# A change to a kernel

A Trainium2 kernel in raw Bass for eight cores. Each change is traced through the code before it is run; then its result is given, and at the end why.

## The inputs

From the reference program:

~~~python
kernel_name = 'mk_macaron_d2_jaxref_r4_f19e78'
~~~

The reference program's inputs, by name, type and shape, before any split over the cores:

~~~text
L0_attn_x: float32 [2, 2048, 256]
L0_attn_q_w: float32 [256, 256]
L0_attn_k_w: float32 [256, 256]
L0_attn_v_w: float32 [256, 256]
L0_attn_Wq: float32 [16, 16, 16]
L0_attn_Wk: float32 [16, 16, 16]
L0_attn_g_w: float32 [256, 256]
L0_attn_g_b: float32 [256]
L0_attn_base_decay_logits: float32 [16, 16]
L0_attn_out_w: float32 [256, 256]
L0_attn_out_b: float32 [256]
L0_attn_ln_g: float32 [256]
L0_attn_ln_b: float32 [256]
L0_ffn_Win: float32 [256, 64]
L0_ffn_bin_: float32 [64]
L0_ffn_W1: float32 [64, 16]
L0_ffn_b1: float32 [64, 16]
L0_ffn_W2: float32 [64, 16]
L0_ffn_b2: float32 [64]
L0_ffn_Wout: float32 [64, 256]
L0_ffn_bout: float32 [256]
L1_attn_Wq: float32 [256, 256]
L1_attn_Wk: float32 [256, 256]
L1_attn_Wv: float32 [256, 256]
L1_attn_Wo: float32 [256, 256]
L1_attn_bo: float32 [256]
L1_ffn_wqkv: float32 [2, 256, 1536]
L1_ffn_q_scale: float32 [2, 64]
L1_ffn_k_scale: float32 [2, 64]
L1_ffn_wo: float32 [2, 512, 256]
L1_ffn_ln_g: float32 [2, 256]
L1_ffn_ln_b: float32 [2, 256]
L1_ffn_w1: float32 [2, 256, 1364]
L1_ffn_b1: float32 [2, 1364]
L1_ffn_w2: float32 [2, 682, 256]
L1_ffn_b2: float32 [2, 256]
~~~

## The kernel

This version passes the check below. Parts that the changes do not touch are left out, as marked.

~~~python
from contextlib import ExitStack
import numpy as np
import concourse.bass as bass
from concourse import mybir
ACT = mybir.ActivationFunctionType
ALU = mybir.AluOpType
AX_X = mybir.AxisListType.X
F32 = mybir.dt.float32
BF16 = mybir.dt.bfloat16
F32R = mybir.dt.float32r
I32 = mybir.dt.int32
P = 128
NCORES = 8
BATCHES = 2
B, T, D = 1, 2048, 256
NT = B * T // P
WT = T // P
KD = D // P
G = 4
GT = G * P
NG = NT // G
# ... lines 22 to 30 left out
def pipeline(units, unroll, stages, each_step=None):
    def program(eng):
        last_lag = max(lag for lag, _ in stages)
        for n in range(units + last_lag):
            for lag, stage in stages:
                if 0 <= n - lag < units:
                    stage(n - lag, (n - lag) % unroll)
            if each_step:
                each_step(n)
    return program
def after_first(n):
    return n > 0
def wait_reuse(eng, sem, unit, depth, per=1):
    if unit >= depth:
        eng.wait_ge(sem, (unit - (depth - 1)) * per)
# ... lines 46 to 49 left out
class Sems:
    phases = 0
    def __init__(self, nc):
        self.nc, self.made = nc, []
        Sems.phases += 1
# ... lines 55 to 58 left out
    def close(self):
        self.nc.clear_and_free_semaphores(self.made)
        self.nc.all_engine_barrier()
class LnBuffers:
    def __init__(self, sb, name, g=G):
        self.g = g
        self.parts = sb(f"{name}_ln_parts", [P, 2, g, 6])
        self.mean_var = sb(f"{name}_ln_mv", [P, 2, g, 2])
        self.var_eps = sb(f"{name}_ln_ve", [P, 2, g])
        self.rstd = sb(f"{name}_ln_rstd", [P, 2, g])
class LnSems:
    def __init__(self, S, name="ln"):
        self.parts, self.mean_var, self.var_eps, self.rstd = (
            S(f"{name}_{x}") for x in ("parts", "mean_var", "var_eps", "rstd"))
def ln_stats(nc, dve, b, s, x, n, p):
    for j in range(b.g):
        at = (n * b.g + j) * D
        nc.vector.bn_stats(b.parts[:, p, j, :], x[:, at:at + D]).then_inc(s.parts, 1)
    dve.wait_ge(s.parts, n * b.g + b.g)
    for j in range(b.g):
        nc.vector.bn_aggr(b.mean_var[:, p, j, :], b.parts[:, p, j, :]).then_inc(s.mean_var, 1)
def ln_scale(nc, pool, b, s, consts, n, p, count=None, g=None):
    g = g or b.g
    pool.wait_ge(s.mean_var, count or n * g + g)
    nc.gpsimd.tensor_tensor(b.var_eps[:, p, 0:g], b.mean_var[:, p, 0:g, 1], consts[:, 1, 0:g], ALU.add).then_inc(s.var_eps, 1)
    pool.wait_ge(s.var_eps, n + 1)
    nc.gpsimd.tensor_tensor(b.rstd[:, p, 0:g], b.var_eps[:, p, 0:g], consts[:, 0, 0:g], ALU.pow).then_inc(s.rstd, 1)
def ln_apply(nc, dve, b, s, x, z, n, p, z_ready, slot=None):
    dve.wait_ge(s.rstd, n + 1)
    for j in range(b.g):
        at = (n * b.g + j) * D
        nc.vector.tensor_scalar(z[:, p if slot is None else slot, j, :], x[:, at:at + D], b.mean_var[:, p, j, 0:1],
                                b.rstd[:, p, j:j + 1], ALU.subtract, ALU.mult).then_inc(z_ready, 1)
class KanWeights:
# ... lines 93 to 109 stand in the diff
        self.bias_high = sb_early("bias_high", [NF, D], F32R)
        self.copies = ((self.win[:, :, 0:NF], w["win"]), (self.win[:, :, NF:P], w["win"]),
                       (self.cols[:, :], w["cols"]), (self.wout[0:NF, :], w["wout"]), (self.wout[NF:P, :], w["wout"]),
                       (self.bout[:, :], w["bout"].to_broadcast([NF, D])))
    def load(self, eng, loaded):
        for to, src in self.copies:
            eng.dma_start(to, src).then_inc(loaded, 16)
def token_wise_kan(nc, x, ident, kan, consts, arrived=None, loaded=None, inner=None, prefetch=None):
    NF, HID, ON_PE = kan.NF, kan.HID, kan.ON_PE
# ... lines 119 to 140 stand in the diff
        def first_use(n):
            return loaded is not None and n == 0
        with nc.Block() as block:
            @block.sync
            def _(sp):
                if prefetch:
                    prefetch(sp)
            @block.gpsimd
            def _(pool):
                if enter:
                    enter.clear()
                if loaded is not None:
# ... lines 153 to 159 stand in the diff
                def prepare(n, p):
# ... lines 161 to 166 stand in the diff
                                            ALU.mult).then_inc(rows_ready, 1)
                    dve.wait_ge(arrived[NG], 16)
                    for i in range(ON_PE):
                        nc.vector.tensor_scalar(kan.diagonal[:, i, :], ident[:, :], w2c[:, i:i + 1], None,
                                                ALU.mult).then_inc(diagonal_ready, 1)
                def out_bias(n, p):
                    if not first_use(n):
                        return
                    dve.wait_ge(bias_summed, 1)
                    nc.vector.tensor_tensor(kan.bias_row[:, :], ps_o[0:NF, 1, 0:D], kan.bout[:, :], ALU.add).then_inc(bias_made, 1)
                    dve.wait_ge(bias_high, 3)
# ... lines 178 to 188 stand in the diff
                            dve.wait_ge(g_begun, n + 1)
                        else:
# ... lines 191 to 196 stand in the diff
                        xs = x[:, ds(n * (G * D) + j * 2 * D, 2 * D)]
                        nc.vector.scalar_tensor_tensor(xs, ps_o[:, j, :], 0.5, xs, ALU.mult,
                                                       ALU.add).then_inc(x_done, 1)
                def statistics(n, p):
                    if arrived:
                        dve.wait_ge(arrived[n], 16)
                    ln_stats(nc, dve, ln, stats, x, n, p)
# ... lines 204 to 218 stand in the diff
                            act.wait_ge(col_ready, 1)
                        act.wait_ge(s_done, n + 1)
                        for i in range(first, last):
                            if i < ON_PE:
                                wait_reuse(act, g_begun, n, 1)
                            else:
                                if after_first(n):
                                    act.wait_ge(g_step, (n - 1) * STEPS + i - ON_PE + 1)
                            nc.scalar.activation(h[:, i, :], ps_s[:, p, :], ACT.Relu, bias=kan.bias[:, i:i + 1],
                                                 scale=w1c[:, i:i + 1]).then_inc(relu_done, 1)
                    return stage
                def cut_bias(n, p):
                    if not first_use(n):
                        return
                    act.wait_ge(bias_made, 1)
                    act.wait_ge(cleared, 3)
# ... lines 235 to 248 stand in the diff
                            last = nc.tensor.transpose(ps_t[:, k, j * P:(j + 1) * P],
                                                       z[:, p, j, k * P:(k + 1) * P], ident[:, :])
                    last.then_inc(z_turned, 1)
                def sum_bias(n, p):
# ... lines 253 to 268 stand in the diff
                    if n >= 2:
                        pe.wait_ge(g_step, (n - 2) * STEPS + 1)
                    for i in range(ON_PE):
                        pe.wait_ge(relu_done, n * HID + i + 1)
                        last = nc.tensor.matmul(ps_g[:, p, :], kan.diagonal[:, i, :], h[:, i, :],
                                                start=(i == 0), stop=(i == ON_PE - 1))
                    last.then_inc(g_begun, 1)
                def outwards(n, p):
# ... lines 277 to 291 stand in the diff
        S.close()
class MemoryWeights:
    LOADS = 9
    def __init__(self, nc, c, w, ident):
        sb = lambda name, shape, dt=F32: c.enter_context(nc.sbuf_tensor("mem_" + name, shape, dt))
        self.rope = w["rope"]
        self.proj = sb("proj", [P, KD, 4, D])
        self.rank = sb("rank", [P, 8, P])
        self.cols = sb("cols", [P, 4 + 2 * B])
        self.ident = ident
        self.own = sb("own", [P, 32])
        self.causal = sb("causal", [P, P], I32)
        self.out_w = sb("out_w", [P, 2, D])
        self.rows = sb("rows", [P, 3, D])
        self.copies = [(self.proj[:, :, :, :], w["proj"]), (self.rank[:, :, :], w["rank"]), (self.cols[:, :], w["cols"]),
                       (self.own[:, :], w["own"]), (self.causal[:, :], w["causal"]), (self.out_w[:, :, :], w["out_w"])] + [
                       (self.rows[:, i, :], w[name].to_broadcast([P, D])) for i, name in enumerate(("out_b", "ln_g", "ln_b"))]
    def load(self, eng, loaded):
        for to, src in self.copies:
            eng.dma_start(to, src).then_inc(loaded, 16)
CL, SL = 32, 8
CT, TILES, STATES = P // CL, T // P, 16
DECAY_MIN = 1e-8
def decay_memory(nc, x, ident, consts, w, loaded, W):
    DH = 16
    with ExitStack() as c:
        sb = lambda name, shape, dt=F32: c.enter_context(nc.sbuf_tensor("mem_" + name, shape, dt))
# ... lines 319 to 322 left out
        z = sb("z", [P, NG, G, D])
# ... lines 324 to 331 left out
        with ExitStack() as c2:
            sb2 = lambda name, shape, dt=F32: c2.enter_context(nc.sbuf_tensor("mem_" + name, shape, dt))
            ps = lambda name, n: c2.enter_context(nc.psum_tensor("mem_" + name, [P, n, 512], F32))
            rank, cols = w.rank, w.cols
            proj_cut = [sb2(f"proj_{part}", [P, KD, 4, D], F32R) for part in ("high", "low")]
            rope = sb2("rope", [P, 2, 2, GT])
            ln = LnBuffers(sb2, "mem")
            zT = [sb2(f"zT_{part}", [P, 2, KD, GT], F32R) for part in ("high", "low")]
# ... lines 340 to 342 left out
            ps_t, ps_q, ps_r, ps_v, = ps("pt", KD), ps("pq", 2), ps("pr", 2), ps("pv", 2)
# ... lines 344 to 348 left out
            stats = LnSems(S)
            z_ready, z_turned, zT_high, zT_low = S("z_ready"), S("z_turned"), S("zT_high"), S("zT_low")
            qk_done, roped, rank_done, rank_out = S("qk_done"), S("roped"), S("rank_done"), S("rank_out")
            gv_done, gate_ready, v_copied = S("gv_done"), S("gate_ready"), S("v_copied")
            with nc.Block() as block:
                @block.sync
                def _(sp):
                    def load_rope(n, p):
                        wait_reuse(sp, roped, n, 2, 8)
                        at = n % (NG // B)
                        sp.dma_start(rope[:, p, :, :], w.rope[:, :, ds(at * GT, GT)]).then_inc(rope_in[p], 16)
# ... lines 360 to 362 left out
                def _(pool):
                    def add_biases(n, p):
                        row = lambda i: w.rows[:, i, :].unsqueeze(1).to_broadcast([P, G, D])
                        pool.wait_ge(z_ready, n * G + G)
                        xs = x[:, n * G * D:(n + 1) * G * D].rearrange("p (g d) -> p g d", d=D)
                        nc.gpsimd.tensor_tensor(xs, xs, row(2), ALU.add).then_inc(x_biased, 1)
                        pool.wait_ge(z_turned, n + 1)
# ... lines 370 to 377 left out
                    def tables(n, p):
# ... lines 379 to 386 left out
                        for e in range(2):
                            for i in range(SL):
                                src = powers[:, :, i - half] if i >= half else inverse[:, :, half - 1 - i]
                                nc.gpsimd.tensor_scalar(tq[:, :, e, i], src, cols[:, 2 + 2 * B + e:3 + 2 * B + e], None,
                                                        ALU.mult).then_inc(tables_step, 1)
                    pool.wait_ge(loaded, 16 * w.LOADS)
# ... lines 393 to 397 left out
                def _(act):
                    act.wait_ge(loaded, 16 * w.LOADS)
                    for k in range(KD):
                        nc.scalar.activation(proj_cut[0][:, k, :, :], w.proj[:, k, :, :], ACT.Identity).then_inc(proj_high, 1)
                    nc.scalar.activation(decay[:, :], cols[:, 2:2 + 2 * B], ACT.Sigmoid).then_inc(decay_a, 1)
                    def turned(n, p):
                        wait_reuse(act, gv_done, n, 2, 4)
                        act.wait_ge(z_turned, n + 1)
                        for k in range(KD):
                            nc.scalar.activation(zT[0][:, p, k, :], ps_t[:, k, :], ACT.Identity).then_inc(zT_high, 1)
                    def gates(n, p):
                        for hf in range(2):
                            act.wait_ge(gv_done, n * 4 + hf + 1)
                            wait_reuse(act, rank_out, n, 1, 4)
                            nc.scalar.activation(gate[:, hf, :], ps_v[:, hf, :], ACT.Sigmoid,
                                                 bias=cols[:, hf:hf + 1]).then_inc(gate_ready, 1)
                        for i in range(2):
                            act.wait_ge(gv_done, n * 4 + i + 3)
                            nc.scalar.activation(v_tok[:, n * G + 2 * i:n * G + 2 * i + 2, :].rearrange("p t d -> p (t d)"),
                                                 ps_v[:, i, :], ACT.Identity).then_inc(v_copied, 1)
                    pipeline(NG, 2, [(2, turned), (3, gates)])(act)
                @block.vector
                def _(dve):
                    def normalise(n, p):
                        ln_apply(nc, dve, ln, stats, x, z, n, p, z_ready, n)
                    def cut_proj(n, p):
                        for k in range(KD if n == 0 else 0):
                            dve.wait_ge(proj_high, k + 1)
                            nc.vector.tensor_tensor(proj_cut[1][:, k, :, :], w.proj[:, k, :, :], proj_cut[0][:, k, :, :],
                                                    ALU.subtract).then_inc(proj_low, 1)
                    def cut_z(n, p):
                        for k in range(KD):
                            dve.wait_ge(zT_high, n * KD + k + 1)
                            nc.vector.tensor_tensor(zT[1][:, p, k, :], ps_t[:, k, :], zT[0][:, p, k, :],
                                                    ALU.subtract).then_inc(zT_low, 1)
                    def turn_qk(m):
                        def stage(n, p):
# ... lines 435 to 438 left out
                            for cs in range(2):
                                nc.vector.tensor_tensor(qc[:, m, cs, :], ps_q[:, m % 2, :], rope[:, p, cs, :],
                                                        ALU.mult).then_inc(roped, 1)
                        return stage
                    def ranks(m):
                        def stage(n, p):
# ... lines 445 to 449 left out
                            else:
                                dve.wait_ge(gate_ready, n * 2 + 2)
                                nc.vector.scalar_tensor_tensor(k_g[:, ds(n * GT + hf * B * T, GT)], ps_r[:, m % 2, :],
                                                               DH ** -0.5, gate[:, hf, :], ALU.mult,
                                                               ALU.mult).then_inc(rank_out, 1)
# ... lines 455 to 531 left out
def turn_group(nc, ps_t, z, ident, p, g=G):
# ... lines 533 to 536 left out
def memory_scan(nc, W, q_r, k_g, v_tok, tables, zeroed, w, y):
# ... lines 538 to 540 left out
    with ExitStack() as c:
        sb = lambda name, shape, dt=F32: c.enter_context(nc.sbuf_tensor("scan_" + name, shape, dt))
# ... lines 543 to 547 left out
        ps_a = [c.enter_context(nc.psum_tensor(f"scan_pa{g}", [P, HALVES, 2, P], F32)) for g in range(4)]
        ps_t = c.enter_context(nc.psum_tensor("scan_pt", [P, 512], F32))
        ps_u = c.enter_context(nc.psum_tensor("scan_pu", [P, 512], F32))
        ps_y = c.enter_context(nc.psum_tensor("scan_py", [P, 2, 512], F32))
        S = Sems(nc)
        q_ready, k_ready, qh_ready, v_ready, vb_ready = (S(x) for x in ("q_ready", "k_ready", "qh_ready", "v_ready", "vb_ready"))
        turned, kT_ready, a_done, a_out, u_done, u_ready = (
# ... lines 555 to 558 left out
        with nc.Block() as block:
# ... lines 560 to 564 left out
            def _(pool):
# ... lines 566 to 583 left out
                def part_v(n, p):
                    for e in range(2):
                        cols = lambda a: a.rearrange("p (g e d) -> p g e d", e=2, d=16)[:, :, e, :]
# ... lines 587 to 646 left out
            def _(pe):
# ... lines 648 to 675 left out
                def outputs(n, p):
# ... lines 677 to 683 left out
                    for h in range(HALVES):
# ... lines 685 to 689 left out
                        for ch in range(CT):
                            for g in range(4):
                                rows = slice(32 * g, 32 * g + 32)
                                cols = slice(h * P + ch * CL, h * P + (ch + 1) * CL)
# ... lines 694 to 699 left out
def memory_out(nc, x, consts, y, z, w):
    g, BANKS = 2, 4
    ng = NT // g
    with ExitStack() as c:
        sb = lambda name, shape, dt=F32: c.enter_context(nc.sbuf_tensor("mo_" + name, shape, dt))
        ln = LnBuffers(sb, "mo", g)
        hres = sb("hres", [P, 3, g * D])
        t2 = sb("t2", [P, 2, g, D])
        ps_o = c.enter_context(nc.psum_tensor("mo_po", [P, BANKS, g * D], F32))
        S = Sems(nc)
        out_done, h_done, t2_done, x_done = (S(name) for name in ("out_done", "h_done", "t2_done", "x_done"))
        s = LnSems(S)
        with nc.Block() as block:
# ... lines 713 to 727 left out
            def _(dve):
# ... lines 729 to 734 left out
                def stats(n, p):
# ... lines 736 to 759 left out
IN = HL * DL
MT = 6
# ... lines 762 to 764 left out
class Groups:
    def __init__(self, size):
        self.size = size
        self.before = [sum(size[:n]) for n in range(len(size) + 1)]
        self.halves = [(many + 1) // 2 for many in size]
        self.halves_before = [sum(self.halves[:n]) for n in range(len(size) + 1)]
        self.of_tile = [n for n, many in enumerate(size) for _ in range(many)]
def local_transformer(nc, x, inner, ident, consts, w, W, masks, nt, skip, sizes, store, stored, again):
    groups = Groups(sizes)
    with ExitStack() as c:
        late = c.enter_context(nc.sbuf_tensor(f"late_{Sems.phases}", [P, (nt - skip) * P], F32))
# ... lines 776 to 787 left out
class LateNorm:
    def __init__(self, nc, sb, S, inner, late, shifted, consts, first, groups):
        self.nc, self.inner, self.late, self.shifted, self.consts = nc, inner, late, shifted, consts
        self.first, self.groups = first, groups
        g = max(groups.size)
        self.parts = sb("parts", [P, 2, g, 12])
        self.ln = LnBuffers(sb, "mlp", g)
        self.s = LnSems(S)
    def sides(self, n, j):
        tile = self.groups.before[n] + j
        at = tile_at(self.first + tile)
        return self.inner[:, at:at + P], self.late[:, tile * P:(tile + 1) * P]
    def stats(self, dve, n, p):
# ... lines 801 to 810 left out
class EnterInner:
    def __init__(self, nc, sb, S, x, inner, consts, g):
        self.nc, self.x, self.inner, self.consts, self.g = nc, x, inner, consts, g
        self.ln = LnBuffers(sb, "in", g)
        self.minus_mean = sb("in_minus_mean", [P, 2, g])
        self.shift = sb("in_shift", [P, 2, g])
        self.s = LnSems(S, "in_ln")
        self.neg_done, self.shift_ready, self.z_done = S("in_neg_done"), S("in_shift_ready"), S("in_z_done")
    def clear(self):
        self.nc.gpsimd.memset(self.inner[:, 0:D], 0.0)
    def stats(self, dve, n, p):
        wait_reuse(dve, self.shift_ready, n, 2)
        ln_stats(self.nc, dve, self.ln, self.s, self.x, n, p)
    def scale(self, pool, n, p):
        nc, ln, g = self.nc, self.ln, self.g
# ... lines 826 to 841 left out
    own, before = n % 3, (n - 1) % 3
    return min(own, before), max(own, before), 2 if n == 0 else 0 if own < before else 1
class WeightLoad:
    COLS, RING = 512, 3
    def __init__(self, nc, S, stage, tag, matrices, steps):
        self.nc, self.stage, self.pieces = nc, stage, []
        for high, low, src in matrices:
            for a in range(0, src.shape[1], self.COLS):
                b = a + self.COLS
                self.pieces.append((high[:, a:b], low[:, a:b], src[:, a:b]))
        self.per_step = -(-len(self.pieces) // steps)
        self.arrived = [S(f"{tag}_in{i}") for i in range(self.RING)]
        self.high_ready, self.low_ready = S(f"{tag}_high"), S(f"{tag}_low")
# ... lines 855 to 861 left out
    def high(self, act, n):
        for i, r, high, _, _ in self.of_step(n):
            act.wait_ge(self.arrived[r], i // self.RING * 16 + 16)
            self.nc.scalar.activation(high, self.stage[:, r, :], ACT.Identity).then_inc(self.high_ready, 1)
    def low(self, dve, n):
        for i, r, high, low, _ in self.of_step(n):
# ... lines 868 to 870 left out
        for i, r, high, low, _ in self.of_step(n):
# ... lines 872 to 875 left out
class LocalWeights:
    def __init__(self, nc, c, w):
        self.nc, self.c, self.w = nc, c, w
    def two(self, name, cols):
        return [self.c.enter_context(self.nc.sbuf_tensor(f"lw_{name}_{part}", [P, cols], F32R, side="right"))
                for part in ("high", "low")]
    def place_attention(self):
        self.stage = self.c.enter_context(
            self.nc.sbuf_tensor("lw_stage", [P, WeightLoad.RING, WeightLoad.COLS], F32, side="right"))
# ... lines 885 to 895 left out
def window_attention(nc, inner, ident, consts, w, W, layer, masks, first, nt, skip, late, shifted, groups, norm):
# ... lines 897 to 900 left out
    with ExitStack() as c:
        sb = lambda name, shape, dt=F32: c.enter_context(nc.sbuf_tensor(tag + name, shape, dt))
# ... lines 903 to 906 left out
        hT = [sb(f"hT_{part}", [P, 4, KD, P + 4], F32R) for part in ("high", "low")]
# ... lines 908 to 914 left out
        turned = sb("turned", [P, 2, IN])
        qk = sb("qk", [P, 2, 2, IN])
        v = sb("v", [P, 4, IN])
        qT = [sb(f"qT_{part}", [P, 4, P], F32R) for part in ("high", "low")]
        kT = [sb(f"kT_{part}", [P, 4, 3, P], F32R) for part in ("high", "low")]
# ... lines 920 to 925 left out
        oT = [sb(f"oT_{part}", [P, 4, P], F32R) for part in ("high", "low")]
        ps = lambda name: c.enter_context(nc.psum_tensor(tag + name, [P, 512], F32))
        ps_qk = [ps("ps_q"), ps("ps_k")]
        ps_s = [ps("ps_s0"), ps("ps_s1")]
        ps_p = [ps("ps_p0"), ps("ps_p1")]
        ps_hv = ps("ps_hv")
        ps_o = ps("ps_o")
        S = Sems(nc)
        load = W.mlp(S, layer, nt - 1)
        table_arrived = [S(f"table_in{i}") for i in range(3)]
        loaded, cleared, table_ready = S("loaded"), S("cleared"), S("table_ready")
# ... lines 937 to 942 left out
        s_done, max_done, nmx_ready, exp_done = S("s_done"), S("max_done"), S("nmx_ready"), S("exp_done")
# ... lines 944 to 953 left out
        with nc.Block() as block:
# ... lines 955 to 1069 left out
            def _(dve):
# ... lines 1071 to 1111 left out
                def cut_qk(n, u):
                    for i, part in enumerate((qT, kT)):
                        high, low = (a[:, :, :] if i == 0 else a[:, :, n % 3, :] for a in part)
# ... lines 1115 to 1146 left out
                def residual(n, u):
# ... lines 1148 to 1157 left out
            def _(pe):
# ... lines 1159 to 1192 left out
                def scores(half):
                    def stage(n, u):
# ... lines 1195 to 1200 left out
                        low, high, _ = key_slots(n)
# ... lines 1202 to 1223 left out
                def weigh(*js):
                    def stage(n, u):
# ... lines 1226 to 1228 left out
                        low, high, _ = key_slots(n)
# ... lines 1230 to 1255 left out
PARTS_OF = ((0, 0), (0, 1), (1, 0))
def add_products(nc, out, pairs):
    for i, (lhs, rhs) in enumerate(pairs):
        last = nc.tensor.matmul(out, lhs, rhs, start=(i == 0), stop=(i == len(pairs) - 1))
    return last
def gated_mlp(nc, inner, ident, consts, w, W, layer, following, first, groups, late, norm, finish):
# ... lines 1262 to 1264 left out
    HID = 682
    LAST, A_ROW = HID - (MT - 1) * P, P // 2
    RING = MT + MT // 2
    tag = f"gm{Sems.phases}_"
    with ExitStack() as c:
        sb = lambda name, shape, dt=F32: c.enter_context(nc.sbuf_tensor(tag + name, shape, dt))
        ps = lambda name, n: c.enter_context(nc.psum_tensor(tag + "ps_" + name, [P, n, 512], F32))
        w1 = [part[:, :].rearrange("p (k m) -> p k m", k=KD) for part in W.w1]
        w2 = W.w2
        cols = sb("cols", [P, 2 * KD + 2 * MT])
        z = sb("z", [P, 2, g, D])
        zT = sb("zT", [P, KD, gt])
        zT_cut = [sb(f"zT_{part}", [P, 2, KD, gt], F32R) for part in ("high", "low")]
# ... lines 1278 to 1280 left out
        u_cut = [sb(f"u_{part}", [P, RING, gt], F32R) for part in ("high", "low")]
        ps_t, ps_g, ps_a, ps_o = ps("t", KD), ps("g", 2), ps("a", 2), ps("o", half)
        S = Sems(nc)
# ... lines 1284 to 1287 left out
        z_ready, z_turned, zT_ready = S("z_ready"), S("z_turned"), S("zT_ready")
        g_done, a_done, gelu_ready, u_ready = S("g_done"), S("a_done"), S("gelu_ready"), S("u_ready")
        out_done, inner_done = S("out_done"), S("inner_done")
        ring = lambda n, m: (n * MT + m) % RING
        u_slot = lambda m: m % 3 if m < MT - 1 else 3
        at = lambda n, j: tile_at(first + groups.before[n] + j)
        with nc.Block() as block:
# ... lines 1295 to 1314 left out
            def _(dve):
                dve.wait_ge(ones_set, 1)
                def cut_z(n, p):
                    for k in range(KD):
                        dve.wait_ge(z_high, n * KD + k + 1)
                        nc.vector.tensor_tensor(zT_cut[1][:, p, k, 0:width(n)], zT[:, k, 0:width(n)], zT_cut[0][:, p, k, 0:width(n)],
                                                ALU.subtract).then_inc(z_low, 1)
                def stats(n, p):
                    if n:
                        norm.stats(dve, n, p)
                def normalise(n, p):
                    wait_reuse(dve, z_turned, n, 2)
                    dve.wait_ge(norm.s.rstd, n + 1)
                    for j in range(groups.size[n]):
                        for i, side in enumerate(norm.sides(n, j)):
                            nc.vector.tensor_scalar(z[:, p, j, i * P:i * P + P], side,
                                                    norm.ln.mean_var[:, p, j, 0:1], norm.ln.rstd[:, p, j:j + 1],
                                                    ALU.subtract, ALU.mult).then_inc(z_ready, 1)
# ... lines 1333 to 1356 left out
                def residual(n, p):
# ... lines 1358 to 1372 left out
            def _(act):
                act.wait_ge(cols_in, 16)
                nc.scalar.activation(gelu_table[:, :], consts[:, 0, 0:1], ACT.Gelu)
                def turned(n, p):
# ... lines 1377 to 1441 left out
CUTS = 2
# ... lines 1443 to 1445 left out
class FullWeights:
    def __init__(self, nc, c):
        self.wo = c.enter_context(nc.sbuf_tensor("full_wo", [P, KD, D], F32))
        self.bo = c.enter_context(nc.sbuf_tensor("full_bo", [P, D], F32))
def attention_inputs(nc, x, x_own, ident, consts, w, q_parts, k_parts, v_all, x_dram, x_stored, own, full, wo_in):
# ... lines 1451 to 1453 left out
    before = [sum(tiles[:u]) for u in range(units + 1)]
# ... lines 1455 to 1458 left out
    with ExitStack() as c:
        sb = lambda name, shape, dt=F32: c.enter_context(nc.sbuf_tensor("ai_" + name, shape, dt))
        ps = lambda name, n: c.enter_context(nc.psum_tensor("ai_ps_" + name, [P, n, 512], F32))
        wp = sb("wp", [P, KD, 3, D])
        ln = LnBuffers(sb, "ai", G)
        z = sb("z", [P, 2, G, D])
        zT = sb("zT", [P, KD, before[units] * P])
        parts = sb("parts", [P, 2, 2, CUTS, GT], F32R)
        ps_t, ps_q, ps_v = ps("t", KD), ps("q", 4), ps("v", 2)
        S = Sems(nc)
        loaded, rows_in, gathered, s = S("loaded"), S("rows_in"), S("gathered"), LnSems(S)
        z_ready, z_turned, zT_ready = S("z_ready"), S("z_turned"), S("zT_ready")
# ... lines 1471 to 1477 left out
        with nc.Block() as block:
# ... lines 1479 to 1509 left out
            def _(act):
                def turned(u, p):
# ... lines 1512 to 1533 left out
            def _(dve):
                def statistics(u, p):
# ... lines 1536 to 1542 left out
                def normalise(u, p):
                    wait_reuse(dve, z_turned, u, 2)
                    dve.wait_ge(s.rstd, u + 1)
                    for j in range(tiles[u]):
                        nc.vector.tensor_scalar(z[:, p, j, :], source(u, j), ln.mean_var[:, p, j, 0:1],
                                                ln.rstd[:, p, j:j + 1], ALU.subtract, ALU.mult).then_inc(z_ready, 1)
                def cut(u, p):
                    for m in range(2):
                        at = u * 2 + m
                        dve.wait_ge(top_ready, at + 1)
                        top, low = (parts[:, p, m, i, 0:width(u)] for i in range(CUTS))
# ... lines 1554 to 1594 left out
def attention_heads(nc, ident, q_parts, k_parts, v_all, o_all):
    COLS = 512
    KC = T // COLS
    QH = QN // 2
# ... lines 1599 to 1601 left out
    RING = PM * QN // COLS
    EXP_ROWS, MAX_ROWS = slice(0, DEPTH_S + CUTS), slice(UPPER, UPPER + DEPTH_S)
    with ExitStack() as c:
        sb = lambda name, shape, dt=F32: c.enter_context(nc.sbuf_tensor("ah_" + name, shape, dt))
# ... lines 1606 to 1618 left out
        ps_s = [c.enter_context(nc.psum_tensor(f"ah_ps_s{i}", [P, COLS], F32)) for i in range(3)]
        ps_o = c.enter_context(nc.psum_tensor("ah_ps_o", [P, COLS], F32))
        S = Sems(nc)
# ... lines 1622 to 1625 left out
        s_done, p_ready, pv_done, num_ready = (S(y) for y in ("s_done", "p_ready", "pv_done", "num_ready"))
# ... lines 1627 to 1629 left out
        with nc.Block() as block:
# ... lines 1631 to 1699 left out
            def _(dve):
                turned = ps_o[:, 0:QH].rearrange("p (j e c r) -> p j e c r", j=3, e=2, c=2)
# ... lines 1702 to 1725 left out
                def max_low(n, u):
                    dve.wait_ge(m2_high, n + 1)
                    nc.vector.scalar_tensor_tensor(m2[:, :, 1], mtop[:, u, :], -1.0, m2[:, :, 0], ALU.mult,
                                                   ALU.subtract).then_inc(m2_low, 1)
# ... lines 1730 to 1738 left out
            def _(pe):
# ... lines 1740 to 1751 left out
                def for_exp(i):
                    def stage(n, u):
# ... lines 1754 to 1764 left out
                        last.then_inc(s_done, 1)
                    return stage
                def weigh(pair):
# ... lines 1768 to 1798 left out
def attention_out(nc, x, inner, ident, consts, full, wo_in, o_all, keep_first):
    with ExitStack() as c:
        sb = lambda name, shape, dt=F32: c.enter_context(nc.sbuf_tensor("ao_" + name, shape, dt))
        ps = lambda name, n: c.enter_context(nc.psum_tensor("ao_ps_" + name, [P, n, 512], F32))
# ... lines 1803 to 1805 left out
        ps_t, ps_o = ps("t", 2 * KD), ps("o", 2 * B)
        S = Sems(nc)
# ... lines 1808 to 1810 left out
        o_turned, oT_ready, out_done, out_ready, x_done = (
            S(y) for y in ("o_turned", "oT_ready", "out_done", "out_ready", "x_done"))
        with nc.Block() as block:
# ... lines 1814 to 1821 left out
            def _(pe):
# ... lines 1823 to 1831 left out
                def project(n, p):
                    pe.wait_ge(oT_ready, n * KD + KD)
                    wait_reuse(pe, out_ready, n, 2, B)
                    for b in range(B):
                        for t in range(2):
                            at = (t * B + b) * P
                            for k in range(KD):
                                last = nc.tensor.matmul(ps_o[:, p * B + b, t * D:(t + 1) * D], oT[:, p, k, at:at + P],
                                                        wo[:, k, :], start=(k == 0), stop=(k == KD - 1))
                        last.then_inc(out_done, 1)
                pipeline((QT // 2), 2, [(1, project), (0, turn)])(pe)
            @block.scalar
            def _(act):
                def turned(n, p):
                    wait_reuse(act, out_done, n, 2, B)
                    act.wait_ge(o_turned, n + 1)
                    for k in range(KD):
                        nc.scalar.activation(oT[:, p, k, :], ps_t[:, p * KD + k, 0:2 * P], ACT.Identity).then_inc(oT_ready, 1)
                pipeline((QT // 2), 2, [(0, turned), (1, lambda n, p: enter.apply(act, n, p))])(act)
            @block.vector
            def _(dve):
                dve.wait_ge(wo_in, 32)
                def add(n, p):
                    for b in range(B):
                        dve.wait_ge(out_done, n * B + b + 1)
                        wait_reuse(dve, x_done, n, 2, B)
                        nc.vector.tensor_tensor(out[:, p * B + b, :].rearrange("p (t d) -> p t d", t=2),
                                                ps_o[:, p * B + b, :].rearrange("p (t d) -> p t d", t=2),
# ... lines 1860 to 1865 left out
                def enter_stats(n, p):
                    dve.wait_ge(x_done, n * B + B)
                    enter.stats(dve, n, p)
                pipeline(QT // 2, 2, [(0, add), (0, enter_stats)])(dve)
                first = inner[:, tile_at(0):tile_at(0) + D]
                dve.wait_ge(keep_in, 16)
                dve.wait_ge(enter.z_done, 1)
                nc.vector.tensor_scalar(first, first, keep[:, :], None, ALU.mult)
        S.close()
def build(nc, ins, out):
    Sems.phases = 0
    x_stored, out_stored = nc.alloc_semaphore("x_stored"), nc.alloc_semaphore("out_stored")
    with ExitStack() as c:
        rows_own = c.enter_context(nc.sbuf_tensor("rows_own", [P, QT], I32))
        ident = c.enter_context(nc.sbuf_tensor("identity", [P, P], F32))
        consts = c.enter_context(nc.sbuf_tensor("consts", [P, 3, 16], F32))
        x = c.enter_context(nc.sbuf_tensor("x_tiles", [P, NT * D], F32))
        rows = lambda dram: dram.rearrange("(n p) d -> p n d", p=P)
        of = lambda prefix: {k[2:]: v for k, v in ins.items() if k.startswith(prefix)}
        x_dram = nc.dram_tensor("x_before_attention", [T, D], F32).ap()
# ... lines 1886 to 1893 stand in the diff
        memory_loaded = S_memory("memory_loaded")
        with nc.Block() as block:
            @block.sync
            def _(sp):
                for n in range(NG):
                    sp.dma_start(x[:, n * G * D:(n + 1) * G * D].rearrange("p (n d) -> p n d", d=D),
                                 rows(ins["x"])[:, n * G:(n + 1) * G, :]).then_inc(arrived[n], 16)
                    if n == 0:
                        sp.dma_start(ident[:, :], ins["ident"]).then_inc(arrived[NG], 16)
            @block.scalar
            def _(act):
                kan.load(act, kan_loaded)
            @block.gpsimd
            def _(pool):
                nc.gpsimd.memset(consts[:, 0, :], -0.5)
                nc.gpsimd.memset(consts[:, 1, :], EPS)
                nc.gpsimd.memset(consts[:, 2, :], -1.0)
# ... lines 1911 to 1916 stand in the diff
        c_memory.close()
        W.place_mlp()
        inner = c.enter_context(nc.sbuf_tensor("inner", [P, (NT + 1) * D], F32))
        token_wise_kan(nc, x, ident, kan, consts, None, None, inner)
        local_transformer(nc, x, inner, ident, consts, {**of("l_"), "table": ins["l_table_all"]}, W,
                          [ins["l_mask"]] * 2, NT, 0, [LG] * (NT // LG), rows(x_dram), x_stored, True)
        x_own = c.enter_context(nc.sbuf_tensor("x_own", [P, QT * D], F32))
        with ExitStack() as c_full:
            o_all = c_full.enter_context(nc.sbuf_tensor("o_all", [P, QT * D], F32))
            v_all = c_full.enter_context(nc.sbuf_tensor("v_all", [P, NU * WT * DF], F32))
            full = FullWeights(nc, c_full)
            S_full = Sems(nc)
            wo_in = S_full("wo_in")
            attention_inputs(nc, x, x_own, ident, consts, of("f_"), q_parts, k_parts, v_all, x_dram, x_stored,
                             (rows_own, ins["rows_own"]), full, wo_in)
            attention_heads(nc, ident, q_parts, k_parts, v_all, o_all)
            attention_out(nc, x_own, inner, ident, consts, full, wo_in, o_all, ins["keep_first"])
            S_full.close()
        local_transformer(nc, x_own, inner, ident, consts, {**of("l_"), "table": ins["l_table_own"]}, W,
                          [ins["l_mask_own"], ins["l_mask"]], QT, HALO_TILES, OWN_GROUPS, rows(out), out_stored, False)
def by_block(w, k=P):
    return np.ascontiguousarray(w.reshape(-1, k, w.shape[-1]).transpose(1, 0, 2))
def kan_arrays(Win, bin_, W1, b1, W2, b2, Wout, bout):
    halves = lambda a: np.ascontiguousarray(a.reshape(64, 2, 8).transpose(1, 0, 2).reshape(P, 8))
    twice = lambda a: np.concatenate([a, a])[:, None]
    cols = np.concatenate([twice(bin_), twice(b2), halves(W1), halves(b1), halves(W2)], 1)
    return {"k_win": by_block(Win), "k_cols": cols, "k_wout": Wout, "k_bout": bout[None, :]}
def memory_arrays(q_w, k_w, v_w, Wq, Wk, g_w, g_b, base_decay_logits, out_w, out_b, ln_g, ln_b):
    proj = np.stack([by_block(a.T) for a in (q_w, k_w, v_w, g_w)], 2)
    rank = np.zeros((P, 8, P), np.float32)
    for m, (w, hf) in enumerate(((Wq, 0), (Wq, 1), (Wk, 0), (Wk, 1))):
# ... lines 1948 to 1954 left out
    cols = np.concatenate([halves(g_b), np.repeat(halves(base_decay_logits.reshape(-1)), B, 1), parity], 1)
    own = (row[:, None] // 16 % 2 == np.arange(32)[None, :] // 16).astype(np.float32)
    causal = ((row[:, None] // CL == row[None, :] // CL) & (row[:, None] <= row[None, :])).astype(np.int32)
    return {"m_proj": proj, "m_rank": rank, "m_cols": cols, "m_rope": rope_table(), "m_own": own, "m_causal": causal,
# ... lines 1959 to 1966 left out
def local_arrays(wqkv, q_scale, k_scale, wo, ln_g, ln_b, w1, b1, w2, b2):
# ... lines 1968 to 1971 left out
    last = 5 * P
# ... lines 1973 to 1980 left out
    cols = np.zeros((2, P, 4 + 12), np.float32)
# ... lines 1982 to 2010 left out
    own, before = np.where(j <= i, 0, far), np.where(j >= i, 0, far)
# ... lines 2012 to 2037 left out
def kernel(**inputs):
# ... lines 2039 to 2047 left out
    for name, a in own.items():
        ins[name] = nc.dram_tensor(f"in_{name}_dram", a.shape, mybir.dt.from_np(a.dtype), kind="ExternalInput").ap()
# ... lines 2050 to 2055 left out
~~~

## The check

Each version is built for the chip and then run in the instruction-level simulator with its race detector on. The run must end, and the outputs must be finite and agree with the reference within bounds. A version can fail by a data race, a semaphore race, a deadlock, NaN or inf, wrong values, a read of memory that it has not written, or a refusal by the build. The simulator fills memory that was never written with NaN and refuses most reads of bytes that still belong to an earlier tile.

## Change 1, to the kernel above

~~~diff
--- before.py
+++ after.py
@@ -93,17 +93,23 @@
     NF, HID = 64, 8
     ON_PE = 3
     LOADS = 6
-    def __init__(self, nc, c, c_early, w):
+    def __init__(self, nc, c, w):
+        self.nc, self.w = nc, w
         sb = lambda name, shape, dt=F32: c.enter_context(nc.sbuf_tensor("kan_" + name, shape, dt))
-        sb_early = lambda name, shape, dt=F32: c_early.enter_context(nc.sbuf_tensor("kan_" + name, shape, dt))
         NF, HID = self.NF, self.HID
-        self.win = sb("win", [P, KD, P])
-        self.wout = sb("wout", [P, D])
+        self.win_cut = [sb(f"win_{part}", [P, KD, P], F32R) for part in ("high", "low")]
+        self.wout_cut = [sb(f"wout_{part}", [P, D], F32R) for part in ("high", "low")]
         self.cols = sb("cols", [P, 2 + 3 * HID])
         self.bias = sb("bias", [P, HID])
         self.diagonal = sb("diagonal", [P, self.ON_PE, P])
         self.out_bias = sb("out_bias", [NF, 2, D], F32R)
         self.ones = sb("ones", [NF, P], F32R)
+    def place_early(self, c_early):
+        nc, w = self.nc, self.w
+        sb_early = lambda name, shape, dt=F32: c_early.enter_context(nc.sbuf_tensor("kan_" + name, shape, dt))
+        NF = self.NF
+        self.win = sb_early("win", [P, KD, P])
+        self.wout = sb_early("wout", [P, D])
         self.b2_rows = sb_early("b2_rows", [NF, P])
         self.bout = sb_early("bout", [NF, D])
         self.bias_row = sb_early("bias_row", [NF, D])
@@ -119,22 +125,25 @@
     with ExitStack() as c:
         sb = lambda name, shape, dt=F32: c.enter_context(nc.sbuf_tensor(f"ff{Sems.phases}_{name}", shape, dt))
         ps = lambda name, n: c.enter_context(nc.psum_tensor(f"ff{Sems.phases}_{name}", [P, n, 512], F32))
-        win, wout, cols = kan.win, kan.wout, kan.cols
+        win, wout, cols = kan.win_cut, kan.wout_cut, kan.cols
         b_in, b_2 = cols[:, 0:1], cols[:, 1:2]
         w1c, b1c, w2c = (cols[:, 2 + HID * i:2 + HID * (i + 1)] for i in range(3))
         ln = LnBuffers(sb, "k")
         z = sb("kan_z", [P, 2, G, D])
-        zT = sb("kan_zT", [P, 2, KD, GT])
+        zT = [sb(f"kan_zT_{part}", [P, 2, KD, GT], F32R) for part in ("high", "low")]
         h = sb("kan_h", [P, HID, GT])
         g = sb("kan_g", [P, 2, GT])
+        g_cut = [sb(f"kan_g_{part}", [P, 2, GT], F32R) for part in ("high", "low")]
         ps_t, ps_s, ps_g, ps_o = ps("kan_pt", KD), ps("kan_ps", 2), ps("kan_pg", 2), ps("kan_po", 2)
         S = Sems(nc)
         rows_ready, bias_summed, bias_made, bias_high, bias_ready = (
             S("rows_ready"), S("bias_summed"), S("bias_made"), S("bias_high"), S("bias_ready"))
         cleared, col_ready, diagonal_ready = S("cleared"), S("col_ready"), S("diagonal_ready")
         stats = LnSems(S)
-        z_ready, z_turned, zT_ready = S("z_ready"), S("z_turned"), S("zT_ready")
+        weights_high, weights_low = S("weights_high"), S("weights_low")
+        z_ready, z_turned, zT_high, zT_low = S("z_ready"), S("z_turned"), S("zT_high"), S("zT_low")
         s_done, relu_done, g_begun, g_step = S("s_done"), S("relu_done"), S("g_begun"), S("g_step")
+        g_high, g_low = S("g_high"), S("g_low")
         out_done, x_done = S("out_done"), S("x_done")
         enter = EnterInner(nc, sb, S, x, inner, consts, G) if inner is not None else None
         STEPS = HID - ON_PE
@@ -153,7 +162,14 @@
                     nc.gpsimd.memset(kan.out_bias[:, :, :].bitcast(F32), 0.0).then_inc(cleared, 1)
                     nc.gpsimd.memset(kan.ones[:, :].bitcast(F32), 1.0).then_inc(cleared, 1)
                     nc.gpsimd.memset(kan.b2_rows[:, :], 1.0).then_inc(cleared, 1)
-                pipeline(NG, 2, [(0, lambda n, p: ln_scale(nc, pool, ln, stats, consts, n, p))] +
+                def normalise(n, p):
+                    wait_reuse(pool, z_turned, n, 2)
+                    pool.wait_ge(stats.rstd, n + 1)
+                    for j in range(G):
+                        at = (n * G + j) * D
+                        nc.gpsimd.tensor_scalar(z[:, p, j, :], x[:, at:at + D], ln.mean_var[:, p, j, 0:1],
+                                                ln.rstd[:, p, j:j + 1], ALU.subtract, ALU.mult).then_inc(z_ready, 1)
+                pipeline(NG, 2, [(0, lambda n, p: ln_scale(nc, pool, ln, stats, consts, n, p)), (0, normalise)] +
                          ([(6, lambda n, p: enter.scale(pool, n, p))] if enter else []))(pool)
             @block.vector
             def _(dve):
@@ -161,6 +177,9 @@
                     if not first_use(n):
                         return
                     dve.wait_ge(loaded, 16 * kan.LOADS)
+                    dve.wait_ge(weights_high, 2)
+                    nc.vector.tensor_tensor(win[1][:, :, :], kan.win[:, :, :], win[0][:, :, :], ALU.subtract).then_inc(weights_low, 1)
+                    nc.vector.tensor_tensor(wout[1][:, :], kan.wout[:, :], wout[0][:, :], ALU.subtract).then_inc(weights_low, 1)
                     nc.vector.scalar_tensor_tensor(kan.bias[:, :], w1c, b_in, b1c, ALU.mult, ALU.add).then_inc(col_ready, 1)
                     dve.wait_ge(cleared, 3)
                     nc.vector.tensor_scalar(kan.b2_rows[:, :], kan.b2_rows[:, :], cols[0:NF, 1:2], None,
@@ -178,11 +197,13 @@
                     for i in range(2):
                         nc.vector.tensor_tensor(kan.out_bias[32:33, i, :], kan.bias_row[32:33, :], kan.bias_high[32:33, :],
                                                 ALU.subtract).then_inc(bias_ready, 1)
-                def normalise(n, p):
-                    wait_reuse(dve, z_turned, n, 2)
-                    ln_apply(nc, dve, ln, stats, x, z, n, p, z_ready)
+                def cut_z(n, p):
+                    for k in range(KD):
+                        dve.wait_ge(zT_high, n * KD + k + 1)
+                        nc.vector.tensor_tensor(zT[1][:, p, k, :], ps_t[:, k, :], zT[0][:, p, k, :], ALU.subtract).then_inc(zT_low, 1)
                 def weigh(n, p):
-                    wait_reuse(dve, out_done, n, 2, 2)
+                    if n >= 2:
+                        dve.wait_ge(g_high, n - 1)
                     for i in range(STEPS):
                         dve.wait_ge(relu_done, n * HID + ON_PE + i + 1)
                         if i == 0:
@@ -191,6 +212,9 @@
                             dve.wait_ge(g_step, n * STEPS + i)
                         nc.vector.scalar_tensor_tensor(g[:, p, :], h[:, ON_PE + i, :], w2c[:, ON_PE + i:ON_PE + i + 1],
                                                        g[:, p, :] if i else ps_g[:, p, :], ALU.mult, ALU.add).then_inc(g_step, 1)
+                def cut_g(n, p):
+                    dve.wait_ge(g_high, n + 1)
+                    nc.vector.tensor_tensor(g_cut[1][:, p, :], g[:, p, :], g_cut[0][:, p, :], ALU.subtract).then_inc(g_low, 1)
                 def residual(n, p):
                     for j in range(2):
                         dve.wait_ge(out_done, n * 2 + j + 1)
@@ -204,15 +228,25 @@
                 def enter_stats(n, p):
                     dve.wait_ge(x_done, n * 2 + 2)
                     enter.stats(dve, n, p)
-                pipeline(NG, 2, [(0, statistics), (0, prepare), (1, normalise), (2, out_bias), (3, weigh), (4, residual)] +
+                pipeline(NG, 2, [(0, statistics), (0, prepare), (2, cut_z), (2, out_bias), (3, weigh), (4, residual), (3, cut_g)] +
                          ([(5, enter_stats)] if enter else []))(dve)
             @block.scalar
             def _(act):
+                def cut_weights(n, p):
+                    if not first_use(n):
+                        return
+                    act.wait_ge(loaded, 16 * kan.LOADS)
+                    nc.scalar.activation(win[0][:, :, :], kan.win[:, :, :], ACT.Identity).then_inc(weights_high, 1)
+                    nc.scalar.activation(wout[0][:, :], kan.wout[:, :], ACT.Identity).then_inc(weights_high, 1)
                 def turned(n, p):
                     wait_reuse(act, s_done, n, 2)
                     act.wait_ge(z_turned, n + 1)
                     for k in range(KD):
-                        nc.scalar.activation(zT[:, p, k, :], ps_t[:, k, :], ACT.Identity).then_inc(zT_ready, 1)
+                        nc.scalar.activation(zT[0][:, p, k, :], ps_t[:, k, :], ACT.Identity).then_inc(zT_high, 1)
+                def high_g(n, p):
+                    wait_reuse(act, out_done, n, 2, 2)
+                    act.wait_ge(g_step, n * STEPS + STEPS)
+                    nc.scalar.activation(g_cut[0][:, p, :], g[:, p, :], ACT.Identity).then_inc(g_high, 1)
                 def relus(first, last):
                     def stage(n, p):
                         if first_use(n):
@@ -235,14 +269,14 @@
                     for i in range(2):
                         nc.scalar.activation(kan.out_bias[0:1, i, :], kan.bias_row[0:1, :], ACT.Identity).then_inc(bias_high, 1)
                     nc.scalar.activation(kan.bias_high[32:33, :], kan.bias_row[32:33, :], ACT.Identity).then_inc(bias_high, 1)
-                pipeline(NG, 2, [(2, turned), (3, relus(0, HID)), (2, cut_bias)] +
+                pipeline(NG, 2, [(0, cut_weights), (2, turned), (3, relus(0, HID)), (3, high_g), (2, cut_bias)] +
                          ([(7, lambda n, p: enter.apply(act, n, p))] if enter else []))(act)
             @block.tensor
             def _(pe):
                 if arrived:
                     pe.wait_ge(arrived[NG], 16)
                 def turn(n, p):
-                    wait_reuse(pe, zT_ready, n, 1, KD)
+                    wait_reuse(pe, zT_low, n, 1, KD)
                     pe.wait_ge(z_ready, n * G + G)
                     for j in range(G):
                         for k in range(KD):
@@ -253,16 +287,14 @@
                     if not first_use(n):
                         return
                     pe.wait_ge(rows_ready, 1)
-                    nc.tensor.matmul(ps_o[:, 1, 0:D], kan.b2_rows[:, :], wout[0:NF, :], start=True, stop=True).then_inc(bias_summed, 1)
+                    nc.tensor.matmul(ps_o[:, 1, 0:D], kan.b2_rows[:, :], kan.wout[0:NF, :], start=True, stop=True).then_inc(bias_summed, 1)
                 def project(n, p):
                     if first_use(n):
-                        pe.wait_ge(loaded, 16 * kan.LOADS)
+                        pe.wait_ge(weights_low, 2)
                     wait_reuse(pe, relu_done, n, 2, HID)
-                    pe.wait_ge(zT_ready, n * KD + KD)
-                    for k in range(KD):
-                        last = nc.tensor.matmul(ps_s[:, p, :], win[:, k, :], zT[:, p, k, :],
-                                                start=(k == 0), stop=(k == KD - 1))
-                    last.then_inc(s_done, 1)
+                    pe.wait_ge(zT_low, n * KD + KD)
+                    add_products(nc, ps_s[:, p, :], [(win[i][:, k, :], zT[j][:, p, k, :])
+                                                     for k in range(KD) for i, j in PARTS_OF]).then_inc(s_done, 1)
                 def begin(n, p):
                     if first_use(n):
                         pe.wait_ge(diagonal_ready, ON_PE)
@@ -277,15 +309,17 @@
                     if first_use(n):
                         pe.wait_ge(bias_ready, 2)
                         pe.wait_ge(bias_high, 3)
-                    pe.wait_ge(g_step, n * STEPS + STEPS)
+                    pe.wait_ge(g_low, n + 1)
                     for j in range(G):
                         if j % 2 == 0:
                             if after_first(n):
                                 pe.wait_ge(x_done, (n - 1) * 2 + j // 2 + 1)
                             nc.tensor.matmul(ps_o[:, j // 2, :], kan.ones[:, :], kan.out_bias[:, :, :].rearrange("p i d -> p (i d)"),
                                              start=True, stop=False)
-                        last = nc.tensor.matmul(ps_o[:, j // 2, (j % 2) * D:(j % 2 + 1) * D],
-                                                g[:, p, j * P:(j + 1) * P], wout[:, :], start=False, stop=(j % 2 == 1))
+                        for i, (a, b) in enumerate(PARTS_OF):
+                            last = nc.tensor.matmul(ps_o[:, j // 2, (j % 2) * D:(j % 2 + 1) * D],
+                                                    g_cut[a][:, p, j * P:(j + 1) * P], wout[b][:, :], start=False,
+                                                    stop=(j % 2 == 1 and i == 2))
                         if j % 2 == 1:
                             last.then_inc(out_done, 1)
                 pipeline(NG, 2, [(1, sum_bias), (1, turn), (2, project), (3, begin), (4, outwards)])(pe)
@@ -1886,8 +1920,10 @@
         q_parts = nc.dram_tensor("q_parts", [NU, CUTS, DF, QN], F32).ap()
         k_parts = nc.dram_tensor("k_parts", [NU, CUTS, DF, T], F32).ap()
         c_memory = c.enter_context(ExitStack())
-        kan = KanWeights(nc, c, c_memory, of("k_"))
+        kan = KanWeights(nc, c, of("k_"))
         memory = MemoryWeights(nc, c_memory, of("m_"), ident)
+        c_early = c.enter_context(ExitStack())
+        kan.place_early(c_early)
         S_memory, S = Sems(nc), Sems(nc)
         arrived = [S(f"x_in{n}") for n in range(NG)] + [S("ident_in")]
         kan_loaded = S("kan_loaded")
@@ -1911,6 +1947,7 @@
         token_wise_kan(nc, x, ident, kan, consts, arrived, kan_loaded,
                        prefetch=lambda sp: memory.load(sp, memory_loaded))
         S.close()
+        c_early.close()
         W = LocalWeights(nc, c, of("l_"))
         decay_memory(nc, x, ident, consts, memory, memory_loaded, W)
         S_memory.close()
~~~

### Trace

1. The diff, hunk by hunk.
- `KanWeights`: `win`, `wout` move to `place_early`. New persistent F32R `win_cut`, `wout_cut`.
- Buffers of `token_wise_kan`: `zT` becomes a high/low pair, `g_cut` is new. Semaphores `weights_high`, `weights_low`, `zT_high`, `zT_low`, `g_high`, `g_low`.
- Pool: gains `normalise` at lag 0, writing `z`, reading `x`, `ln.mean_var`, `ln.rstd`.
- DVE `prepare`: two subtractions fill the low weights.
- DVE: `normalise` is removed, `cut_z` (lag 2) and `cut_g` (lag 3) are added, and the wait of `weigh` changes.
- ACT: `cut_weights`, `high_g`; `turned` writes `zT[0]`.
- PE: `turn`, `project`, `outwards` use new waits and three products each.
- `build`: `c_early` opens after `memory` and closes after `S.close()`.

2. Names and lifetimes. `kan.win` and `kan.wout` are read by `cut_weights`, `prepare` and `sum_bias`, all under `first_use(n)`, so only in the first call. `c_early.close()` follows that call. `copies` is built in `place_early`, before `kan.load`. Of the `win` and `wout` tensors the second call reads only `win_cut` and `wout_cut`, which live in `c`. `c_early` is opened after the memory weights and closed before them. Closed.

3. Weights. ACT waits `loaded` at 16*6 and increments `weights_high` twice. DVE waits for 2, then increments `weights_low` twice. PE waits `weights_low` 2 before its first `project`. `sum_bias` reads raw `kan.wout` after `rows_ready`, which DVE increments after its own `loaded` wait. Every write precedes its read.

4. `ps_t` and `zT`. Each k is 512 fp32, one bank. For unit n, ACT reads bank k and increments `zT_high`; DVE waits `n * KD + k + 1` before reading the same bank. While DVE is in bank 0, ACT may be in bank 1, so there is no collision. `turn(n)` waits `zT_low` at 2n, which covers both readers. `turned(2)` rewrites slot 0 of `zT[0]` after `s_done >= 1`, the end of `project(0)`; `cut_z(2)` inherits that through `zT_high`. Closed.

5. Could the new chain deadlock? NT = 16, so NG = 4. STEPS = 5.
- Step 2: PE runs `turn(1)` and `project(0)`; both need `zT_low` 2, given by DVE `cut_z(0)` after ACT `turned(0)`. `turned(0)` needs `z_turned` 1 from PE step 1. `cut_bias(0)` and `out_bias(0)` then exchange `bias_made` and `bias_high`.
- Step 3: ACT `turned(1)`, `relus(0)`, `high_g(0)` waiting `g_step` 5. DVE `cut_z(1)`, `weigh(0)`, `cut_g(0)` waiting `g_high` 1. PE `begin(0)` needs three relus. No cycle.
- Step 4: PE `outwards(0)` needs `g_low` 1, from DVE step 3; `residual(0)` then finds `out_done` 2 and precedes `cut_g(1)`, which `outwards(0)` does not need.
- Steps 5 and 6: `weigh(2)` needs `g_high` 1 and `weigh(3)` needs 2, both from earlier steps. `high_g(3)` needs `out_done` 4, from `outwards(1)`.
The chain advances.

6. `g` and `g_cut`. `weigh(2)` rewrites `g[:, 0, :]`. ACT's read by `high_g(0)` ends before `g_high` 1. The read by `cut_g(0)` is on DVE, in step 3 against step 5; `residual(0)` in step 4 waits `out_done`, which PE raises only after `g_low` 1, the increment of `cut_g(0)`. `g_cut[0]` slot 0 is rewritten after `out_done` 2, which ends `outwards(0)`; `g_cut[1]` follows through `g_high`. PSUM accumulation in `outwards` still has one `start=True` per bank, and the products add to it. Closed.

7. `z` on Pool. `normalise(n)` waits `z_turned >= n - 1` for n >= 2, so `turn(n - 2)` has ended. It waits `rstd` at n + 1 after the `pow` on the same engine. PE waits `z_ready` at 4n + 4. `x` of group n is changed only by `residual(n)`, downstream of `out_done`. The operands are all in SBUF, legal for GpSimd. Closed.

8. Waits that left with DVE's `normalise`. `ln_apply` did `dve.wait_ge(s.rstd, n + 1)` and itself read `mean_var`. `LnBuffers.mean_var` is `[P, 2, g, 2]`, so unit 2 reuses slot 0 of unit 0. Question: what now keeps `statistics(2)` behind Pool's reads for unit 0?
- Writer: `statistics(2)` waits only `arrived[2]` (nothing in the second call), then `ln_stats` does four `bn_stats`, waits `s.parts` at 12, which is DVE's own count, and `bn_aggr` writes `mean_var[:, 0, j, :]`.
- Readers: Pool `ln_scale(0)` reads `mean_var[:, 0, 0:4, 1]`; Pool `normalise(0)` reads `ln.mean_var[:, 0, j, 0:1]` for four tiles.
- DVE before that point: step 0 is `statistics(0)` and `prepare(0)`; step 1 is `statistics(1)` alone. At step 2, `statistics` is first in the list and `cut_z(0)`, whose `zT_high` wait would imply that `normalise(0)` ended, comes after it.

9. Could a `prepare` wait help? It waits `loaded`, `weights_high`, `cleared` 3 and `arrived[NG]`. `cleared` is incremented by Pool memsets issued before its pipeline, so it orders nothing of `ln_scale(0)` or `normalise(0)`. In the second call `first_use` is false and even those waits vanish. `arrived[2]` comes from a DMA that waits for no Pool work. No line orders the pair.

10. Units 3 and 1. At step 3 DVE has passed `cut_z(0)` only, so it knows that `normalise(0)` ended. `statistics(3)` rewrites slot 1, read by `normalise(1)`, with `cut_z(1)` again later in the step. The same gap recurs. Formerly `normalise(0)` ran on DVE at step 1, ahead of `statistics(2)`, with its `rstd` wait covering `ln_scale(0)`.

11. Would the overwrite also give wrong values? If DVE runs ahead, unit 0 would be normalised with a mean of unit 2, finite but wrong. That depends on timing: DVE needs eight more `bn_stats` while Pool does small operations and four tile-wide ones. The absence of an order does not depend on it.

12. Space: the cuts add 2 KiB of persistent weights per partition, and the phase adds 8 KiB of `zT` and 8 KiB of `g_cut`. Allocation lines are left out, so no total can be formed; the phase's own buffers are near 53 KiB, far from 208 KiB.

13. Weighing. Weights, `zT`, `g`, `z` and the step order close. One fault stands: DVE's `bn_aggr` for unit 2 writes `mean_var` slot 0 with nothing ordering it after Pool's reads for unit 0. It is present on every schedule, in the first token-wise phase, ahead of any comparison of values. The forecast is a data race.

Verdict before the run: it fails with a data race (chance of passing: 5 in 100).

### Result

The version failed with a data race.

~~~text
RaceCondition: Single-core race (core 0)
WRITE(ff2_k_ln_mv) without proper synchronization with prior op READ(ff2_k_ln_mv) which is Pool instruction #12, but this WRITE is only synchronized with Pool instructions through #10.
Prior Instruction I-102 :  PL TensorTensor wait:S[ln_mean_var_3]>=4 out=[dt.float32@ff2_k_ln_ve_set:[[8, 128], [1, 4]]] in=[dt.float32@ff2_k_ln_mv_set+1:[[16, 128], [2, 4]], dt.float32@consts_set+16:[[48, 128], [1, 4]]] op=AluOpType.add  update:S[ln_var_eps_3]++1
Current Instruction I-178 : DVE BNStatsAggregate wait:S[ln_parts_3]>=12 out=[dt.float32@ff2_k_ln_mv_set:[[16, 128], [1, 2]]] in=[dt.float32@ff2_k_ln_parts_set:[[48, 128], [1, 6]]]  update:S[ln_mean_var_3]++1
~~~

## Trying a fix

Step 8 found this: I-102 is `ln_scale(0)` reading `ff2_k_ln_mv`, Pool #12; I-178 is the first `bn_aggr` of `statistics(2)`, behind `ln_parts_3` 12 but covered only through Pool #10. `statistics` must wait for `normalise(n - 2)`, the slot's last Pool reader.

~~~diff
--- before.py
+++ after.py
@@ -223,4 +223,5 @@
                                                        ALU.add).then_inc(x_done, 1)
                 def statistics(n, p):
+                    wait_reuse(dve, z_ready, n, 2, G)
                     if arrived:
                         dve.wait_ge(arrived[n], 16)
~~~

For unit 2 the wait is `z_ready` 4, for unit 3 it is 8: all tiles of `normalise(n - 2)`, which itself follows `ln_scale(n - 2)` through `rstd`. Pool's next `mean_var` wait inherits this, so `rstd` reuse is ordered too. `normalise(n - 2)` needs nothing from `statistics(n)`, so no cycle forms. The remaining risks are an unprinted allocation total and a later race that the first stop hid. Chance of passing: 86 in 100.

The patched version passed the check.

The run confirms that the wait closes the race in both token-wise calls, in the simulator; the patched version was not run on a chip. It cures the fault and keeps `normalise` on Pool. It gives up the overlap of `bn_stats` for units 2 and 3 with Pool's `normalise` two units earlier: only `bn_aggr` rewrites `mean_var`, yet the wait stands ahead of both. The wait could also stand in `ln_stats`, between its two loops, where it would hold only the rewrite of `mean_var`; that was not run.

## Why change 1 failed

Before the change, DVE ran `normalise(0)` at step 1, and `dve.wait_ge(s.rstd, n + 1)` in `ln_apply` placed Pool's read of `mean_var` before `statistics(2)`; DVE's own reads were ahead of it on the same queue, and the wait for `s.parts` at 12 in `ln_stats`, on later DVE instructions, covered them.

The rule, from the message and the code: a rewrite of a shared slot needs a wait that implies its last reader on the other engine. A chip is exposed as well: the Trainium skill's architecture overview calls unsynchronised concurrent access a real hazard between independent engines. Whether this kernel's timing meets it is not run.

The trace in hindsight. Step 8 decided it: it saw that the `rstd` wait had left DVE and that `cut_z(0)` comes too late in the step to replace it. Step 9 rightly excluded `cleared` and `arrived`, and step 10 carried the gap to unit 3. Step 1 is wrong on one point that does not touch the cause: `turn` gets a new wait but still makes its transposes alone, and only `project` and `outwards` use three products. The patched version settles units 2 and 3, since its wait asks for `z_ready` 4 and 8. Its pass also supports, for the simulator only, the orders closed in steps 2 to 7, and its build the space left open in step 12. Wrong values from step 11 are not run.

To carry over. When a stage moves from one engine to another, list the waits that left with it. Then check, for each reused slot that the stage reads or that those waits protected, that the next rewrite is still ordered after every reader, by a wait of its own or through a chain of waits. Here the message names `ln_scale`, a reader that did not move.
